# A change to a kernel

A Trainium2 kernel in raw Bass. Each change is traced through the code before it is run; then its result is given, and at the end why.

## The inputs

From the reference program:

~~~python
kernel_name = 'mk_seq_postln_d1_jaxref_r8_d91f28'
~~~

The reference program's inputs, by name, type and shape:

~~~text
L0_attn_x: float32 [8, 512, 256]
L0_attn_w_qkv: float32 [256, 768]
L0_attn_w_out: float32 [256, 256]
L0_ffn_gate_w: float32 [16, 256]
L0_ffn_gate_b: float32 [16]
L0_ffn_w1: float32 [16, 176, 256]
L0_ffn_b1: float32 [16, 176]
L0_ffn_w2: float32 [16, 256, 176]
L0_ffn_b2: float32 [16, 256]
L0_ffn_w3: float32 [16, 176, 256]
L0_ffn_b3: float32 [16, 176]
L0_ffn_ws1: float32 [352, 256]
L0_ffn_bs1: float32 [352]
L0_ffn_ws2: float32 [256, 352]
L0_ffn_bs2: float32 [256]
L0_ffn_ws3: float32 [352, 256]
L0_ffn_bs3: float32 [352]
~~~

## The kernel

This version passes the check below. Parts that the changes do not touch are left out, as marked.

~~~python
from contextlib import ExitStack
import numpy as np
import concourse.bass as bass
from concourse import mybir
P = 128
B, S, D = 8, 512, 256
HEADS, HD = 16, 16
E, H, HS, TOP_K = 16, 176, 352, 6
KD = D // P
QT = S // P
GH = 4
NG = HEADS // GH
# ... lines 13 to 35 left out
ST = 3
HALF = 2
HT_TOK = HALF * P
HALVES = T_ALL // HT_TOK
HC1 = 10
T1 = ST * HC1
# ... lines 42 to 102 left out
PROLOGUE = ["q0", "k0", "q1", "k1", "v0", "v1", "m"]
EPILOGUE = list(BATCH_BEFORE)
WARM_UP, KEEP_WARM = 16, 8
SCATTERS_AT = {(0, 1): 1, (0, 4): 1, (0, 6): 1}
SCATTERS_AT.update({(1, s): 1 for s in (2, 3, 4, 5)})
SCATTERS_AT.update({(2, s): 1 for s in (0, 1, 2, 3, 6, 7)})
SCATTERS_AT.update({(3, s): 2 if s in (2, 4, 6) else 1 for s in range(SUBS)})
SCATTERS_LAST = {(0, s): 1 for s in (1, 2, 3, 4, 5, 6)}
SCATTERS_LAST.update({(1, s): 1 for s in (0, 2, 3, 4, 5)})
SCATTERS_LAST.update({(2, s): 1 for s in (0, 1, 2, 3, 6, 7)})
SCATTERS_LAST.update({(3, 0): 1, (3, 1): 1, (3, 2): 2, (3, 3): 1, (3, 4): 2})
RANK_AT = (0, 0)
SPLIT_BIAS_AT = {(1 + n // 4, 2 * (n % 4)): n for n in range(8)}
ROWS_TILE = 1
FIRST_W_AT = {(0, 4): 0, (1, 0): 1, (1, 4): 2, (2, 0): 3, (2, 6): 4, (3, 2): 5}
EPILOGUE_AT = {2: ("t0", "t1"), 4: ("p0", "p1"), 6: ("x0", "x1"), 8: ("r",), 10: ("d",)}
NORMALIZE_TILE, SOFTMAX_TILE, STORE_X1_TILE, RANK_TILE = 5, 9, 8, 10
SCATTERS_UP_TO_INVERSE = 9
TABLE_TILES = (11, 12, 14)
PADS_FROM = 14
W_ITEMS = ST + E
W_ORDER = (0, 1, 14, 2, 3, 4, 5, 6, 7, 8, 9, 10, 11, 12, 13, 15)
W_ITEM_AT = {2: 6, 4: 7, 6: 8, 9: 9, 12: 10, 14: 11, 16: 12, 18: 13, 20: 14}
W_LOAD_AT = {13: 12, 15: 13, 17: 14}
W_FRONT, W_ON_SP = max(W_ITEM_AT.values()) + 1, min(W_LOAD_AT.values())
LATE_W = W_ITEMS - W_FRONT
LATE_TURNS, END_TURNS = 2, 1
LATE_W_AT = {6 * m + 4 + half: (m, half) for m in range(LATE_W) for half in range(2)}
LATE_LOAD_AT = {6 * m: m for m in range(LATE_W)}
LATE_CHECK = 4
ON_PE = UNROLL * LATE_TURNS
BIAS_LOADS = 4
BIAS_LOAD_AT = {4 * n + 2: n for n in range(BIAS_LOADS)}
END_LOADS = BLOCKS - LAST_BLOCKS - END_TURNS * UNROLL
END_LOAD_AT = {END_LOADS + n: n for n in range(ST + 1)}
END_SPLIT_AT = {END_LOADS + 7 + 2 * i: i for i in range(ST)}
assert END_LOADS >= 4 * (T_ALL // P)
assert all((e - (E - TOP_K)) * T_ALL >= P * (UNROLL * LATE_TURNS + LATE_CHECK) for e in W_ORDER[W_FRONT - ST:])
AFTER_SCORES, AFTER_ATTEND, AFTER_ROUTER, AFTER_RANK, AFTER_TABLES, AFTER_SCATTER = 2, 5, 9, 12, 13, 15
FINAL_ORDER = (10, 0, 1, 11, 2, 3, 12, 4, 5, 13, 6, 7, 14, 8, 9, 15)
# ... lines 143 to 149 stand in the diff
Y_ROWS = P * -(-(T_ALL + P) // (P * Y_PIECES))
GAP, GAP2 = 352, 3160
def fills_of(g, s):
    done = sum(FILLS_OF_SUB[g][:s])
    return tuple(range(done, done + FILLS_OF_SUB[g][s]))
def key_of(stage, g=None):
    return [k for k in MISC if MISC[k] == stage and g in (None, k[0])][0]
def has(b, g, stage):
    first, last = isinstance(b, int) and b == 0, isinstance(b, int) and b == B - 1
    if first and stage in BATCH_BEFORE:
        return False
    return not (last and (stage in NEXT_BATCH or (stage == "m" and g == NG - 1)))
MISC_FIRST = [k for k in MISC if has(0, k[0], MISC[k])]
def fill_of(n, b=1):
    return n % 2, (b - 1) * (len(MISC) // 2) + (n + 1) // 2
def fill_no(b, key):
    if isinstance(b, int) and b == 0:
        return fill_of(len(PROLOGUE) + MISC_FIRST.index(key) + 1)
    keys = list(MISC)
    if isinstance(b, int) and b == B - 1:
        keys = [k for k in keys if has(b, k[0], MISC[k])]
    return fill_of(len(PROLOGUE) + len(MISC_FIRST) + keys.index(key) + 1, b)
FILLS_BEFORE_EPILOGUE = (
    len(PROLOGUE) + len(MISC_FIRST) + (B - 2) * len(MISC) + len([k for k in MISC if has(B - 1, k[0], MISC[k])])
)
assert len(MISC) % 2 == 0
def epilogue_fill(stage):
    return fill_of(FILLS_BEFORE_EPILOGUE + EPILOGUE.index(stage) + 1)
def postln_layer(nc, xT, x, wqk, wv, wo, gw, gb, ws, we, be, b13, b2s, out):
    fp32, f32r, bf16 = mybir.dt.float32, mybir.dt.float32r, mybir.dt.bfloat16
    i32, u32 = mybir.dt.int32, mybir.dt.uint32
    ALU, ACT, AX = mybir.AluOpType, mybir.ActivationFunctionType, mybir.AxisListType
    ctx = ExitStack()
    phase_a = ExitStack()
    phase_b, phase_w, phase_z, phase_l, phase_s = ExitStack(), ExitStack(), ExitStack(), ExitStack(), ExitStack()
    def sem(name):
        return ctx.enter_context(nc.semaphore(name))
    def sb(name, shape, dt=fp32, where=ctx):
        return where.enter_context(nc.sbuf_tensor(name, shape, dt))
    def sa(name, shape, dt=fp32):
        return sb(name, shape, dt, phase_a)
    with ctx:
# ... lines 192 to 254 left out
        before = sa("before", [P, P], bf16)
# ... lines 256 to 287 left out
        late_raw = sb("late_raw", [P, W_COLS], where=phase_l)
        phase_l.close()
        sb("raw_end", [P, 2 * W_COLS - 2 * (2 * KD * P + HB + KD * P + P)])
        hidden = [sb(f"hidden{n}", [P, HT_TOK]) for n in range(2)]
        h_hi = [sb(f"h_hi{n}", [P, HT_TOK], f32r) for n in range(2)]
        h_lo = [sb(f"h_lo{n}", [P, HT_TOK], f32r) for n in range(2)]
        X1T = [sb("x1T_0", [P, 2, KD, HT_TOK], f32r), sb("x1T_1", [P, 2, KD, HT_TOK], f32r, phase_s)]
        w_shared = sb("ws_hi_lo", [P, ST, 2, 6, P], f32r, phase_s)
        W = [w_shared[:, :, n] for n in range(2)]
        phase_s.close()
        bias_tab = sb("bias_tab", [P, E * UP])
        z_sb = [sb(f"z_sb{n}", [P, HALF, D], where=phase_z) for n in range(2)]
        x1T_raw = [sb(f"x1T_raw{n}", [P, KD, HT_TOK], where=phase_z) for n in range(2)]
        phase_z.close()
        y_sb = [sb(f"y_sb{n}", [P, D]) for n in range(4)]
        xb = [sb(f"xb{n}", [P, PAY]) for n in range(4)]
        w_all = sb("we_hi_lo", [P, E, 2, W_COLS], f32r, phase_b)
        w_flat = w_all[:].rearrange("p e n c -> p (e n c)")
        phase_b.close()
        end_raw = sb("end_raw", [P, ST, 6 * P])
        w_end = sb("w_end", [P, ST, 2, 6, P], f32r)
        W_END = [w_end[:, :, n] for n in range(2)]
        X1T_END = [X1T[0], sb("x1T_end", [P, 2, KD, HT_TOK], f32r)]
        fin_x = [sb(f"fin_x{n}", [P, HALF, D]) for n in range(HALVES)]
        fin_z = [sb(f"fin_z{n}", [P, HALF, D]) for n in range(HALVES)]
        fin_y = [sb(f"fin_y{n}", [P, HALF, D]) for n in range(HALVES)]
        x1T_late = [sb(f"x1T_late{n}", [P, KD, HT_TOK]) for n in range(HALVES - HC1 - 1)]
        fin_stats = sb("fin_stats", [P, HALVES, HALF, 6])
        fin_mv = sb("fin_mv", [P, HALVES, HALF, 2])
        fin_var = sb("fin_var", [P, HALVES, HALF])
        fin_rstd = sb("fin_rstd", [P, HALVES, HALF])
        fin_shift = sb("fin_shift", [P, HALVES, HALF])
        psum = ctx.enter_context(nc.psum_tensor("psum", [P, 8, S], fp32))
        st = [psum[:, n, :] for n in range(ST_BANKS)]
        sm = [psum[:, n, :] for n in (2, 4, 5)]
        ov = psum[:, 6, :]
        shared = [psum[:, n, :] for n in (3, 7)]
        shared_late = [psum[:, n, :] for n in (6, 7)]
        PROLOGUE_BANKS = [psum[:, n, :] for n in (2, 0, 1, 3, 6, 7)]
# ... lines 327 to 332 stand in the diff
        w_loaded = sem("w_loaded")
        gw_loaded = sem("gw_loaded")
        xT_loaded = sem("xT_loaded")
        xres_loaded = sem("xres_loaded")
        cleared = sem("cleared")
        ones_set = sem("ones_set")
        consts = sem("consts")
        warm_set = sem("warm_set")
        w_hi_done = sem("w_hi_done")
        w_lo_done = sem("w_lo_done")
        xT_hi_done = sem("xT_hi_done")
        xT_lo_done = sem("xT_lo_done")
        misc_full = [sem(f"misc_full{n}") for n in range(2)]
        misc_free = [sem(f"misc_free{n}") for n in range(2)]
        rest_done = sem("rest_done")
        part_m_done = sem("part_m_done")
        part_l_done = sem("part_l_done")
        stack_loaded = [sem(f"stack_loaded{n}") for n in range(2)]
        sm_full = sem("sm_full")
        sm_free = sem("sm_free")
        shift_step = sem("shift_step")
        shift_loaded = sem("shift_loaded")
        st_full = sem("st_full")
        exp_done = sem("exp_done")
        mask_done = sem("mask_done")
        pv_done = sem("pv_done")
        attn_T_done = sem("attn_T_done")
        rows_full = sem("rows_full")
        rows_used = sem("rows_used")
        recip_done = sem("recip_done")
        t_lo_done = sem("t_lo_done")
        ln_step = sem("ln_step")
        rstd_step = sem("rstd_step")
        x1_done = sem("x1_done")
        x1_stored = sem("x1_stored")
        router_step = sem("router_step")
        router_exp = sem("router_exp")
        rank_step = sem("rank_step")
        index_done = sem("index_done")
# ... lines 372 to 388 left out
        late_w_loaded = sem("late_w_loaded")
        late_w_hi = sem("late_w_hi")
        late_w_lo = sem("late_w_lo")
        x1T_hi_done = sem("x1T_hi_done")
        x1T_lo_done = sem("x1T_lo_done")
        late_loaded = [sem(f"late_loaded{n}") for n in range(len(x1T_late))]
        uv_tile_full = sem("uv_tile_full")
        gated_done = sem("gated_done")
        hidden_done = sem("hidden_done")
        h_hi_done = sem("h_hi_done")
        h_lo_done = sem("h_lo_done")
        down_done = sem("down_done")
        z_done = sem("z_done")
        z_stored = [sem(f"z_stored{n}") for n in range(2)]
        xb_loaded = [sem(f"xb_loaded{n}") for n in range(4)]
        xb_used = sem("xb_used")
        xt_full = sem("xt_full")
        x_hi_done = sem("x_hi_done")
        x_lo_done = sem("x_lo_done")
        uv_full = sem("uv_full")
        silu_done = sem("silu_done")
        hb_done = sem("hb_done")
        ht_full = sem("ht_full")
        hb_hi_done = sem("hb_hi_done")
        hb_lo_done = sem("hb_lo_done")
        hb_ones = sem("hb_ones")
        bias_step = sem("bias_step")
        bias_loaded = sem("bias_loaded")
        combine_done = sem("combine_done")
        y_full = sem("y_full")
        y_out = sem("y_out")
        added = [sem(f"added{n}") for n in range(SUMS)]
        y_set = sem("y_set")
        seeded = sem("seeded")
        tab_loaded = sem("tab_loaded")
        end_loaded = sem("end_loaded")
        end_hi = sem("end_hi")
        end_lo = sem("end_lo")
        fin_loaded = [sem(f"fin_loaded{n}") for n in range(HALVES)]
# ... lines 428 to 433 stand in the diff
        fin_rstd_done = sem("fin_rstd_done")
        fin_shift_done = sem("fin_shift_done")
        fin_done = sem("fin_done")
        out_stored = sem("out_stored")
        block = ctx.enter_context(nc.Block())
        PARTS3 = ((0, 0), (0, 1), (1, 0))
        LAST = B - 1
        STEPS_R = 11
        STORED = 32
        SCATTERS = QT * TOP_K
        TABLE_STEPS = 11
        RANKED = 3
        def x1T_of(hc):
            return x1T_d[hc // 2, :, :, hc % 2 * HT_TOK:hc % 2 * HT_TOK + HT_TOK]
        def raw_x1T(hc):
            if hc < HC1 + 1:
                return x1T_raw[hc % 2], x1T_loaded[hc % 2], 16 * (hc // 2 + 1)
            return x1T_late[hc - HC1 - 1], late_loaded[hc - HC1 - 1], 16
        def x1T_at(hc):
            return (X1T if hc < HC1 + 1 else X1T_END)[hc % 2]
        def weights_at(T):
            return W if T < T1 else W_END
        def rows_of(flat, hc):
            rows = flat[hc * HT_TOK:hc * HT_TOK + HT_TOK]
            return rows.rearrange("(p q) d -> p q d", q=HALF)
        def in_order(src, dst, hc):
            return (src[:].rearrange("p k (t q) -> p k q t", q=HALF), dst.rearrange("p k (q t) -> p k q t", q=HALF))
        def split_x1_of(T):
            return T // ST + 1 if T % ST == 1 and T // ST + 1 < HALVES else None
        def tokens_of(rows, t):
            return rows[t * S:t * S + S].rearrange("(q p) d -> p q d", p=P)
        def settle(eng, passed):
            eng.sem_inc(passed, 1)
        def moved(j0, k):
            return j0 + (k // UNROLL) * UNROLL, k % UNROLL
        def by_blocks(eng, body):
            for turn in range(LATE_TURNS):
                body(UNROLL * turn, turn == 0, False)
            with eng.Fori(0, BLOCKS // UNROLL - LATE_TURNS - END_TURNS) as turn:
                body(UNROLL * turn + LATE_TURNS * UNROLL, False, False)
            for turn in range(BLOCKS // UNROLL - END_TURNS, BLOCKS // UNROLL):
                body(UNROLL * turn, False, False)
            body(BLOCKS - LAST_BLOCKS, False, True)
        def adds_by_turns(eng, body):
            a_turn = 16 * (UNROLL // SUMS)
            for turn in range(LATE_TURNS):
                body(UNROLL * turn, a_turn * turn, turn == 0, False)
            with eng.Fori(0, BLOCKS // UNROLL - LATE_TURNS - END_TURNS) as turn:
                body(UNROLL * turn + LATE_TURNS * UNROLL, a_turn * turn + a_turn * LATE_TURNS, False, False)
            for turn in range(BLOCKS // UNROLL - END_TURNS, BLOCKS // UNROLL):
                body(UNROLL * turn, a_turn * turn, False, False)
            body(BLOCKS - LAST_BLOCKS, a_turn * (BLOCKS // UNROLL), False, True)
        def blocks_of(last):
# ... lines 487 to 494 stand in the diff
            sp.dma_start(xT_raw[:], xT[0]).then_inc(xT_loaded, 16)
            sp.dma_start(wv_raw, wv).then_inc(w_loaded, 16)
            sp.dma_start(wo_raw, wo).then_inc(w_loaded, 16)
            sp.dma_start(gw_raw[:], gw).then_inc(gw_loaded, 16)
            sp.dma_start(gate_b[:], gb).then_inc(gw_loaded, 16)
            def load_stack(nb, par, half):
                stacks = ((stack_q[par], Q_BLOCKS), (stack_k[par], K_BLOCKS))
                for n, part in ((0, 0), (1, 0), (0, 1), (0, 2), (1, 1), (1, 2)):
                    tile = 2 * half + n
                    if nb == 0 and tile == K_BY_ACT and part == 0:
                        continue
                    bank, count = fill_of(tile + 1) if nb == 0 else fill_no(nb - 1, key_of(QK[tile]))
                    ready, value = ((misc_free[bank], count), (part_m_done, 4 * nb + tile + 1),
                                    (part_l_done, 4 * nb + tile + 1))[part]
                    dst, blocks = stacks[n]
                    sp.wait_ge(ready, value)
                    for j in range(len(blocks)):
                        if blocks[j] == part:
                            sp.dma_start(
                                dst[j:STACK:STACK // HD, half * HEADS // 2:(half + 1) * HEADS // 2, :],
                                parts[n][part][:, half, :]).then_inc(stack_loaded[half], 16)
            def load_shift(G, par, gpar, g):
                sp.wait_ge(shift_step, 3 * G + 3)
                for j in range(SHIFT_ROWS):
                    sp.dma_start(
                        stack_q[par][STACK + j:STACK + j + 1, GH * g:GH * g + GH, :], shift_parts[gpar][j][:]
                    ).then_inc(shift_loaded, 16)
            def set_third_sum(piece):
                rows = y_d[Y_ROWS * piece:min(Y_ROWS * piece + Y_ROWS, T_ALL + P)]
                sp.dma_start(rows.rearrange("(q p) d -> p q d", p=P),
                             pad_block[:, 0:D].unsqueeze(1).to_broadcast([P, rows.shape[0] // P, D])).then_inc(y_set, 16)
            def iteration(b, par):
                last = isinstance(b, int) and b == LAST
                first = isinstance(b, int) and b == 0
                if last:
                    load_first_chunk()
                    load_w(2)
                if not last:
                    if not first:
# ... lines 534 to 606 left out
            def load_blocks(j0, first, last):
# ... lines 608 to 612 left out
                if first:
# ... lines 614 to 616 left out
                    sp.wait_ge(x1T_lo_done, HC1 + 1)
# ... lines 618 to 622 left out
            def load_final(i, src, dst):
                sp.dma_start(dst[i][:], rows_of(src, i)).then_inc((fin_third_loaded if src is y_d else fin_loaded)[i], 16)
            def store_final(k):
                i = FINAL_ORDER[k]
                sp.wait_ge(fin_done, k + 1)
                sp.dma_start(rows_of(out, i), fin_x[i][:]).then_inc(out_stored, 16)
# ... lines 629 to 638 left out
            late = T_ALL + P - HC1 * HT_TOK
            sp.dma_start(z_d[HC1 * HT_TOK:T_ALL + P].rearrange("(q p) d -> p q d", p=P),
# ... lines 641 to 654 left out
            for hc in range(HC1 + 2, HALVES):
                load_x1T(hc)
            for n, src, dst in ((0, x1_d, fin_x), (1, z_d, fin_z), (2, y_d, fin_y)):
# ... lines 658 to 660 left out
            for i in FINAL_ORDER[FINAL_FIRST:]:
                load_final(i, x1_d, fin_x)
                load_final(i, z_d, fin_z)
                load_final(i, y_d, fin_y)
# ... lines 665 to 668 left out
        def _(pe):
# ... lines 670 to 771 left out
            def misc_stage(b, g, stage, bank, tp=0):
# ... lines 773 to 775 left out
                elif stage[0] == "v":
                    project_v(misc, full, int(stage[1]))
                elif stage == "m":
                    transpose_max(misc, full, 4 * b + (g + 1), (g + 1) % 2)
                elif stage[0] == "t":
# ... lines 781 to 783 left out
                elif stage[0] == "p":
                    project_out(misc, full, b - 1, int(stage[1]))
                elif stage[0] == "x":
# ... lines 787 to 789 left out
                elif stage == "r":
# ... lines 791 to 834 left out
            for G in range(2):
                for f in range(FILLS):
                    scores_for_max(G, 0, G, f)
                    if (G, f) == (1, 1):
                        for bank in range(2):
                            pe.wait_ge(misc_free[bank], 3)
                        transpose_max(*fill(fill_of(len(PROLOGUE))), 0, 0)
            pe.wait_ge(ones_set, 2)
            pe.wait_ge(w_lo_done, 4)
            for b in range(B):
                iteration(b, b % 2)
            def epilogue(t):
                if t == 0:
                    for kt in (1, 2, 3):
                        attend(NG * B - 1, LAST % 2, NG - 1, kt)
                if t == ROWS_TILE:
                    transpose_out(NG * B - 1)
                for stage in EPILOGUE_AT.get(t, ()):
                    misc_stage(B, 0, stage, fill(epilogue_fill(stage), shared_late), LAST % 2)
            def shared_up(T):
                t, hc, n = T % ST, T // ST, bank_of(T)
                if T < ST:
                    pe.wait_ge(wt_lo, t + 1)
                if T1 <= T < T1 + ST:
                    pe.wait_ge(end_lo, t + 1)
                if t == 0:
                    pe.wait_ge(x1T_lo_done, hc + 1)
                if T in (T1, T1 + 1):
                    pe.wait_ge(hb_done, BLOCKS - 1 + T - T1)
                elif T >= 2:
                    pe.wait_ge(hidden_done, T - 1)
                src = x1T_at(hc)
                for i in range(2):
                    last = three_pass(uv_ps[n][:, i * HT_TOK:(i + 1) * HT_TOK],
                                      lambda a, k: weights_at(T)[a][:, t, 2 * i + k, :],
                                      lambda b, k: src[:, b, k, :])
                last.then_inc(uv_tile_full, 1)
            def shared_down(T):
                t, hc, n = T % ST, T // ST, bank_of(T)
# ... lines 874 to 885 stand in the diff
            def block_tables():
                pe.wait_ge(table_step, TABLE_STEPS)
                nc.tensor.transpose(tables_ps[0:4, 0:P], of_block[:], ident[:])
                for q in range(2):
                    last = nc.tensor.matmul(tables_ps[:, P + q * P:2 * P + q * P],
                                            expert_of[:, q:q + 1].to_broadcast([P, P]), ident[:], start=True, stop=True)
                last.then_inc(blocks_full, 1)
            def x_rows(j0, k):
                pe.wait_ge(xb_loaded[k % 4], 4 * j0 + 16 * (k // 4 + 1))
                for d in range(KD):
                    last = nc.tensor.transpose(xt_ps[k % 2][:, d * P:d * P + P], xb[k % 4][:, d * P:d * P + P], ident[:])
                last.then_inc(xt_full, 1)
            def block_up(j0, k, e, at, first):
                uv = uv_ps[k % 2][:, 0:UP]
                if not (first and k < 2):
                    pe.wait_ge(hb_done, j0 + (k - 1))
                pe.wait_ge(x_lo_done, j0 + (k + 1))
                on_pe = isinstance(j0, int) and j0 < ON_PE
                if not on_pe:
                    pe.wait_ge(seeded, j0 + (k + 1 - ON_PE))
                else:
                    nc.tensor.matmul(uv, one_expert[:, bass.ds(e, 1)].to_broadcast([BIAS_ROWS, P]), bias_parts[:],
                                     start=True, stop=False)
                for d in range(KD):
                    for a, b in PARTS3:
                        last = nc.tensor.matmul(uv, (xb_hi, xb_lo)[a][k % 2][:, d, :],
                                                w_flat[:, bass.ds(at + b * W_COLS + d * UP, UP)],
                                                start=False, stop=d == KD - 1 and (a, b) == PARTS3[-1],
                                                skip_group_check=not on_pe)
                last.then_inc(uv_full, 1)
            def block_hT(j0, k, early):
                pe.wait_ge(hb_done, j0 + (k + 1))
                if not (early and k < 2):
                    pe.wait_ge(hb_lo_done, j0 + (k - 1))
                elif k == 0:
                    pe.wait_ge(hb_ones, 4)
                nc.tensor.transpose(ht_ps[k % 2][:, 0:P], hb[k % 2][:, 0:P], ident[:])
                nc.tensor.transpose(ht_ps[k % 2][:, P:2 * P],
                                    hb[k % 2][:, P:HB], ident[:]).then_inc(ht_full, 1)
            def block_down(j0, k, at, early):
# ... lines 926 to 928 left out
                elif k == 0:
                    pe.wait_ge(z_done, HC1)
                y = y_ps[k % 2][:, 0:D]
# ... lines 932 to 964 left out
            for T in range(T1):
# ... lines 966 to 971 left out
            shared_down(T1 - 2)
            shared_down(T1 - 1)
# ... lines 974 to 983 left out
            shared_up(T1)
            block_hT(end, k, False)
            block_down(end, k - 1, earlier[0], False)
            shared_up(T1 + 1)
            block_down(end, k, earlier[1], False)
            for T in range(T1 + 2, T_SH):
# ... lines 990 to 994 left out
        def _(act):
# ... lines 996 to 1027 left out
            def misc_stage(b, g, stage, no, misc=None):
# ... lines 1029 to 1045 left out
                elif stage[0] == "v":
# ... lines 1047 to 1049 left out
                elif stage == "m":
# ... lines 1051 to 1057 left out
                elif stage[0] == "t":
# ... lines 1059 to 1062 left out
                elif stage[0] == "x":
# ... lines 1064 to 1077 left out
            def split_x1(hc):
                src, loaded, value = raw_x1T(hc)
                act.wait_ge(loaded, value)
                if hc >= 2 and hc != HC1 + 1:
# ... lines 1082 to 1141 left out
            def high(T):
# ... lines 1143 to 1145 left out
                copy(h_hi[bank_of(T)][:], hidden[bank_of(T)][:]).then_inc(h_hi_done, 1)
# ... lines 1147 to 1167 left out
            def weigh(j0, k, adds, early):
# ... lines 1169 to 1172 left out
                elif k == 0:
                    for n in range(2):
                        act.wait_ge(z_stored[n], 16 * (HC1 // 2))
                nc.scalar.activation(y_sb[k % 4][:], y_ps[k % 2][:, 0:D], ACT.Copy,
                                     scale=combine[:, k:k + 1]).then_inc(y_out, 1)
            def load_late_w(m):
                if m == 0:
                    act.wait_ge(down_done, T1)
# ... lines 1181 to 1188 left out
            def load_end(n):
                if n < ST:
                    act.dma_start(end_raw[:, n], ws[n]).then_inc(end_loaded, 16)
                else:
                    act.dma_start(x1T_late[0][:], x1T_of(HC1 + 1)).then_inc(late_loaded[0], 16)
# ... lines 1194 to 1244 left out
            def normalized(m):
                i = FINAL_ORDER[m]
                act.wait_ge(fin_shift_done, [first <= m for first, _ in FINAL_GROUPS].count(True))
                for q in range(HALF):
                    last = nc.scalar.activation(fin_x[i][:, q, :], fin_x[i][:, q, :], ACT.Identity,
# ... lines 1250 to 1267 left out
            for T in range(T1):
# ... lines 1269 to 1273 left out
                if T % ST == ST - 1 and T // ST + 3 < HC1 + 1:
# ... lines 1275 to 1288 left out
            high(T1 - 1)
            store_z(HC1 - 2)
            store_z(HC1 - 1)
# ... lines 1292 to 1300 left out
            silu(T1)
            high_h(end, k, False)
            weigh(end, k - 1, adds, False)
            silu(T1 + 1)
            high(T1)
            split_x1(HC1 + 1)
            weigh(end, k, adds, False)
            for T in range(T1 + 2, T_SH):
# ... lines 1309 to 1312 left out
                if T >= FINAL_FROM + NORMALIZED_BEHIND:
                    normalized(T - FINAL_FROM - NORMALIZED_BEHIND)
            high(T_SH - 1)
            for m in range(T_SH - FINAL_FROM - NORMALIZED_BEHIND, HALVES):
                normalized(m)
        @block.vector
        def _(dve):
# ... lines 1320 to 1356 left out
            def misc_stage(b, tp, stage, no):
                t = b - 1
                if stage[0] == "p":
# ... lines 1360 to 1366 left out
                    nc.vector.tensor_tensor(x1p[tp][:, 2 * f:2 * f + 2, 0:D],
                                            banks_of(b)[bank].rearrange("p (q d) -> p q d", q=2),
                                            x_res[:, 2 * f:2 * f + 2, :], ALU.add).then_inc(misc_free[bank], 1)
# ... lines 1370 to 1382 left out
            def split_shift(G, gpar, no, step):
# ... lines 1384 to 1387 left out
                elif step == 1:
# ... lines 1389 to 1404 left out
            def route(t, tp, no, part):
                base = STEPS_R * t
                if part == 0:
# ... lines 1408 to 1411 left out
                    nc.vector.tensor_tensor(logits[:], rows[:, :, 0:E], logit_lo[:], ALU.add).then_inc(
                        misc_free[no[0]], 1)
                elif part == 1:
# ... lines 1415 to 1419 left out
                elif part == 2:
# ... lines 1421 to 1427 left out
                elif part == 3:
                    dve.wait_ge(router_step, base + 6)
                    nc.vector.tensor_tensor(biased[:, :, 0:E], gate[:],
                                            gate_b[:].unsqueeze(1).to_broadcast([P, QT, E]),
                                            ALU.add).then_inc(router_step, 1)
# ... lines 1433 to 1437 left out
                else:
# ... lines 1439 to 1444 left out
                    if not (isinstance(t, int) and t < 2):
                        ids = x1p[tp][:, :, ID_COL:ID_COL + 1].bitcast(i32)
                        nc.vector.tensor_scalar(ids, ids, 2 * S, None, ALU.add)
# ... lines 1448 to 1451 left out
            def rank(t, tp, no):
# ... lines 1453 to 1455 left out
                nc.vector.tensor_tensor(place[:], full[:, 0:QT * E].rearrange("p (q e) -> p q e", q=QT),
                                        carry[:].unsqueeze(1).to_broadcast([P, QT, E]), ALU.add).then_inc(rank_step, 1)
                dve.wait_ge(rank_step, RANKED * t + 1)
                nc.vector.tensor_tensor(carry[:], full[:, QT * E:QT * E + E], carry[:], ALU.add).then_inc(
# ... lines 1460 to 1469 left out
            def expert_rows(no):
# ... lines 1471 to 1477 left out
                nc.vector.tensor_scalar(skip[:], n_blocks[:], -float(P), float(CAP), ALU.mult, ALU.add).then_inc(
                    table_step, 1)
                settle(dve, passed_dve)
                nc.vector.tensor_tensor_scan(last_block[:], scan_ones[:], n_blocks[:], 0.0, ALU.mult,
                                             ALU.add).then_inc(table_step, 1)
            def block_rows():
# ... lines 1484 to 1495 left out
                nc.vector.scalar_tensor_tensor(of_block[:, 0:2], block_no[:], float(P), skipped_rows[:], ALU.mult,
                                               ALU.add).then_inc(table_step, 1)
# ... lines 1498 to 1613 left out
            def hide(T):
                n = bank_of(T)
                dve.wait_ge(gated_done, T + 1)
                nc.vector.scalar_tensor_tensor(hidden[n][:], uv_ps[n][:, HT_TOK:2 * HT_TOK],
                                               bias[:, 1, T % ST:T % ST + 1], hidden[n][:], ALU.add,
                                               ALU.mult).then_inc(hidden_done, 1)
            def low(T):
                dve.wait_ge(h_hi_done, T + 1)
                n = bank_of(T)
                nc.vector.tensor_tensor(h_lo[n][:], hidden[n][:], h_hi[n][:].bitcast(fp32),
                                        ALU.subtract).then_inc(h_lo_done, 1)
            def shared_out(hc):
# ... lines 1626 to 1628 left out
                nc.vector.tensor_tensor(z_sb[hc % 2][:], y_ps[hc % 2].rearrange("p (q d) -> p q d", q=HALF),
                                        b2_rows[:].unsqueeze(1).to_broadcast([P, HALF, D]), ALU.add).then_inc(z_done, 1)
            def low_x(j0, k, early):
                dve.wait_ge(x_hi_done, j0 + (k + 1))
                nc.vector.tensor_tensor(xb_lo[k % 2][:], xt_ps[k % 2][:, 0:D].rearrange("p (d t) -> p d t", d=KD),
                                        xb_hi[k % 2][:].bitcast(fp32), ALU.subtract).then_inc(x_lo_done, 1)
            def low_h(j0, k):
                dve.wait_ge(hb_hi_done, j0 + (k + 1))
                nc.vector.tensor_tensor(hb_lo[k % 2][:], ht_ps[k % 2][:, 0:P], hb_hi[k % 2][:, 0, :].bitcast(fp32),
                                        ALU.subtract)
                nc.vector.tensor_tensor(hb_hi[k % 2][PACK:PACK + HR, 1, :], ht_ps[k % 2][0:HR, P:2 * P],
                                        hb_hi[k % 2][0:HR, 1, :].bitcast(fp32), ALU.subtract).then_inc(hb_lo_done, 1)
            def weights_of(j0, k):
                nc.vector.scalar_tensor_tensor(pick[:, k % 4, :], expert_no[:], block_e[:, bass.ds(j0 + k, 1)],
                                               xb[k % 4][:, D:ID_COL], ALU.is_equal, ALU.mult,
                                               accum_out=combine[:, k:k + 1]).then_inc(combine_done, 1)
                nc.vector.tensor_copy(tokens[:, k:k + 1], xb[k % 4][:, ID_COL:ID_COL + 1].bitcast(u32)).then_inc(
                    xb_used, 1)
            def block_hide(j0, k):
                dve.wait_ge(silu_done, j0 + (k + 1))
                nc.vector.tensor_tensor(hb[k % 2][:, 0:H], uv_ps[k % 2][:, H:2 * H], hb[k % 2][:, 0:H], ALU.mult).then_inc(
                    hb_done, 1)
            def low_end_w(i):
                dve.wait_ge(end_hi, i + 1)
                nc.vector.tensor_tensor(W_END[1][:, i], end_raw[:, i].rearrange("p (s n) -> p s n", s=6),
                                        W_END[0][:, i].bitcast(fp32), ALU.subtract).then_inc(end_lo, 1)
            def split_late_w(m, half):
                e = W_ORDER[W_FRONT - ST + m]
                cols = slice(W2_AT * half, W_COLS if half else W2_AT)
                dve.wait_ge(late_w_hi, 2 * m + half + 1)
                nc.vector.tensor_tensor(w_all[:, e, 1, cols], late_raw[:, cols], w_all[:, e, 0, cols].bitcast(fp32),
                                        ALU.subtract).then_inc(late_w_lo, 1)
            def blocks(j0, first, last):
                for k in range(blocks_of(last)):
                    block_hide(j0, k)
                    if not (first and k < 1):
                        low_h(*moved(j0, k - 1))
                    if not (last and k >= LAST_BLOCKS - 2):
                        low_x(*moved(j0, k + 2), first)
                        weights_of(*moved(j0, k + 2))
                    if isinstance(j0, int) and j0 + k in LATE_W_AT:
                        split_late_w(*LATE_W_AT[j0 + k])
                    if isinstance(j0, int) and j0 + k in END_SPLIT_AT:
                        low_end_w(END_SPLIT_AT[j0 + k])
# ... lines 1673 to 1684 stand in the diff
                    last = nc.vector.bn_stats(fin_stats[:, m, q, :], fin_x[i][:, q, :])
                last.then_inc(fin_stats_done, 1)
                dve.wait_ge(fin_stats_done, m + 1)
                settle(dve, passed_dve)
                for q in range(HALF):
                    last = nc.vector.bn_aggr(fin_mv[:, m, q, :], fin_stats[:, m, q, :])
                last.then_inc(fin_mv_done, 1)
                for first, end in FINAL_GROUPS:
                    if m == end - 1:
                        units = slice(first, end)
                        dve.wait_ge(fin_mv_done, m + 1)
                        nc.vector.tensor_scalar(fin_var[:, units, :], fin_mv[:, units, :, 1], EPS, None,
                                                ALU.add).then_inc(fin_var_done, 1)
            def final_shift(k):
                units = slice(*FINAL_GROUPS[k])
                dve.wait_ge(fin_rstd_done, k + 1)
                nc.vector.scalar_tensor_tensor(fin_shift[:, units, :], fin_mv[:, units, :, 0], -1.0,
                                               fin_rstd[:, units, :], ALU.mult, ALU.mult).then_inc(fin_shift_done, 1)
            def low_t(stage):
                no, k = epilogue_fill(stage), int(stage[1])
                dve.wait_ge(misc_free[no[0]], no[1])
                nc.vector.tensor_tensor(t_lo[:, k, :], t_raw[:, k, :], t_hi[:, k, :].bitcast(fp32),
                                        ALU.subtract).then_inc(t_lo_done, 1)
            for T in range(T1):
                for stage in EPILOGUE_AT.get(T - 1, ()):
                    if stage[0] in "tx":
                        low_t(stage)
                hide(T)
                if T >= 1:
                    low(T - 1)
                if split_x1_of(T) is not None:
                    low_x1(split_x1_of(T))
                if T in W_ITEM_AT:
                    split_w(W_ITEM_AT[T])
                if T >= 5 and (T - 5) % ST == 0:
                    shared_out((T - 5) // ST)
                epilogue(T)
            low(T1 - 1)
            shared_out(HC1 - 1)
            for k in range(2):
# ... lines 1725 to 1728 left out
            hide(T1)
            low_h(end, k)
            hide(T1 + 1)
            low(T1)
            low_x1(HC1 + 1)
            for T in range(T1 + 2, FINAL_FROM + HALVES):
                if T < T_SH:
                    hide(T)
                if T - 1 < DVE_LOW_UP_TO:
# ... lines 1738 to 1740 left out
                m = T - FINAL_FROM
# ... lines 1742 to 1748 left out
        def _(pool):
# ... lines 1750 to 1771 left out
            def inverse_std(ready, step, c):
# ... lines 1773 to 1775 left out
                nc.gpsimd.tensor_scalar(var_eps[:, tiles], mean_var[:, tiles, 1], EPS, None, ALU.add).then_inc(
# ... lines 1777 to 1802 left out
            def split_bias(step, masks):
# ... lines 1804 to 1810 left out
                elif step == 1:
                    nc.gpsimd.tensor_tensor(rest_rows, raw, bias_parts[:], ALU.subtract).then_inc(bias_step, 1)
                elif step == 2:
                    nc.gpsimd.tensor_copy(bias_parts[32:64, :], bias_rest[32:64, 0:UP]).then_inc(bias_step, 1)
                elif step == 3:
                    nc.gpsimd.tensor_copy(bias_parts[64:96, :], bias_rest[64:96, 0:UP]).then_inc(bias_step, 1)
                elif step == 4:
                    nc.gpsimd.tensor_tensor(bias_raw[64:96, 0:UP], bias_rest[64:96, 0:UP], bias_parts[64:96, :],
                                            ALU.subtract).then_inc(bias_step, 1)
                elif step == 5:
                    nc.gpsimd.tensor_copy(bias_parts[64:96, :], bias_raw[64:96, 0:UP]).then_inc(bias_step, 1)
                elif step == 6:
                    nc.gpsimd.tensor_tensor(one_expert[:], ident_bf[0:BIAS_ROWS, 0:E], ident_bf[0:BIAS_ROWS, 32:32 + E],
                                            ALU.add).then_inc(bias_step, 1)
                else:
                    nc.gpsimd.tensor_tensor(one_expert[:], one_expert[:], ident_bf[0:BIAS_ROWS, 64:64 + E],
                                            ALU.add).then_inc(bias_step, 1)
# ... lines 1828 to 1864 left out
            nc.gpsimd.iota(block_no[:], pattern=[[P, 2]], base=0, channel_multiplier=1,
                           allow_small_or_imprecise_dtypes=True).then_inc(consts, 1)
            nc.gpsimd.iota(expert_no[:], pattern=[[1, E]], base=0, channel_multiplier=0,
                           allow_small_or_imprecise_dtypes=True).then_inc(consts, 1)
            for tile in range(4):
                last_part(0, tile)
            split_x(1)
            for b in range(B):
                iteration(b, b % 2)
            def low(T):
                pool.wait_ge(h_hi_done, T + 1)
                n = bank_of(T)
                nc.gpsimd.tensor_tensor(h_lo[n][:], hidden[n][:], h_hi[n][:].bitcast(fp32),
                                        ALU.subtract).then_inc(h_lo_done, 1)
            def bias_rows():
                pool.wait_ge(wt_lo, W_FRONT)
                for n in range(2):
                    pool.wait_ge(scattered[n], 16 * SCATTERS * (B // 2))
                for n in range(2):
                    nc.gpsimd.memset(hb[n][:, H:H + 1], 1.0).then_inc(hb_ones, 1)
                    nc.gpsimd.memset(hb[n][:, H + 1:HB], 0.0).then_inc(hb_ones, 1)
            def add_rows(j0, k, adds, early):
                pool.wait_ge(y_out, j0 + (k + 1))
                if not (early and k < SUMS):
                    pool.wait_ge(added[k % SUMS], adds + 16 * (k // SUMS))
                elif k == 0:
                    pool.wait_ge(x1_stored, STORED * (B + 1))
                    pool.wait_ge(z_set, 32)
                elif k == 1:
                    for n in range(2):
                        pool.wait_ge(z_stored[n], 16 * (HC1 // 2))
                else:
                    pool.wait_ge(y_set, 16 * Y_PIECES)
                settle(pool, passed_pool)
                nc.gpsimd.indirect_dma_start(
                    out=(x1_d, z_d, y_d)[k % SUMS][:, :], out_offset=bass.IndirectOffsetOnAxis(ap=tokens[:, k:k + 1], axis=0),
                    in_=y_sb[k % 4][:], in_offset=None, compute_op=ALU.add).then_inc(added[k % SUMS], 16)
            def blocks(j0, adds, first, last):
                for k in range(blocks_of(last)):
                    add_rows(j0, k, adds, first)
# ... lines 1905 to 1911 stand in the diff
                scatter(LAST - 1, 1 - LAST % 2, n)
            for n in range(SCATTERS):
                scatter(LAST, LAST % 2, n)
            bias_rows()
            adds_by_turns(pool, blocks)
            def final_inverse(k):
                first, end = FINAL_GROUPS[k]
                units = slice(first, end)
                pool.wait_ge(fin_var_done, k + 1)
                nc.gpsimd.tensor_tensor(fin_rstd[:, units, :], fin_var[:, units, :],
                                        half_neg[:, 0:HALF * (end - first)].rearrange("p (m q) -> p m q", q=HALF),
                                        ALU.pow).then_inc(fin_rstd_done, 1)
            for T in range(DVE_LOW_UP_TO, FINAL_FROM + HALVES):
                m = T - FINAL_FROM
                if T < T_SH:
                    low(T)
                if m == 0:
                    final_sum(0)
                    final_sum(1)
                for k, (_, end) in enumerate(FINAL_GROUPS):
                    if m == end:
                        final_inverse(k)
                if m + 2 < HALVES:
                    final_sum(m + 2)
            final_inverse(len(FINAL_GROUPS) - 1)
def laid_out(i):
    f = {k: np.asarray(v) for k, v in i.items()}
    x = f["L0_attn_x"]
    wqkv = f["L0_attn_w_qkv"].reshape(KD, P, 3, 2, HEADS // 2, HD)
    wqk = wqkv[:, :, 0:2].transpose(1, 0, 3, 2, 5, 4).reshape(P, KD * 4 * P)
    wv = f["L0_attn_w_qkv"].reshape(KD, P, 3, D)[:, :, 2].transpose(1, 0, 2).reshape(P, KD * D)
    ws = np.zeros((ST, P, 6, P), np.float32)
    b13 = np.zeros((P, 2, ST), np.float32)
    padded = np.zeros((ST * P, D), np.float32)
    for n, (w, bias) in enumerate((("L0_ffn_ws1", "L0_ffn_bs1"), ("L0_ffn_ws3", "L0_ffn_bs3"))):
        padded[0:HS] = f[w]
        ws[:, :, 2 * n:2 * n + 2, :] = padded.reshape(ST, P, KD, P).transpose(0, 3, 2, 1)
        column = np.zeros(ST * P, np.float32)
        column[0:HS] = f[bias]
        b13[:, n, :] = column.reshape(ST, P).T
    padded[0:HS] = f["L0_ffn_ws2"].T
    ws[:, :, 4:6, :] = padded.reshape(ST, P, KD, P)
    we = np.zeros((E, P, W_COLS), np.float32)
    for n, name in enumerate(("L0_ffn_w1", "L0_ffn_w3")):
        w = f[name].transpose(0, 2, 1).reshape(E, KD, P, H)
        for k in range(KD):
            we[:, :, k * UP + n * H:k * UP + n * H + H] = w[:, k]
    w2 = f["L0_ffn_w2"].transpose(0, 2, 1)
    we[:, :, W2_AT:W2_AT + D] = w2[:, 0:P]
    for row in (0, PACK):
        we[:, row:row + HR, W2_AT + D:W_COLS] = w2[:, P:H]
    we[:, HR, W2_AT + D:W_COLS] = f["L0_ffn_b2"]
    return {
        "xT": np.concatenate([x, x[:1]]).reshape(B + 1, S, KD, P).transpose(0, 3, 2, 1),
        "x": x.reshape(B, QT, P, D).transpose(0, 2, 1, 3),
        "wqk": wqk,
        "wv": wv,
        "wo": f["L0_attn_w_out"].reshape(KD, P, D).transpose(1, 0, 2).reshape(P, KD * D),
        "gw": f["L0_ffn_gate_w"].T.reshape(KD, P, E).transpose(1, 0, 2),
        "gb": np.broadcast_to(f["L0_ffn_gate_b"], (P, E)),
        "ws": ws,
# ... lines 1973 to 1990 left out
~~~

## The check

Each version is built for the chip and then run in the instruction-level simulator with its race detector on. The run must end, and the outputs must be finite and agree with the reference within bounds. A version can fail by a data race, a semaphore race, a deadlock, NaN or inf, wrong values, a read of memory that it has not written, or a refusal by the build. The simulator fills memory that was never written with NaN and refuses most reads of bytes that still belong to an earlier tile.

## Change 1, to the kernel above

~~~diff
--- before.py
+++ after.py
@@ -143,7 +143,7 @@
 FINAL_FIRST = 2
 FINAL_GROUPS = ((0, 4), (4, 8), (8, 12), (12, 14), (14, 16))
 NORMALIZED_BEHIND = 6
-FINAL_FROM = DVE_LOW_UP_TO = T1 + 6
+FINAL_FROM, DVE_LOW_UP_TO = T1 + 8, T1 + 6
 SPLIT_FIRST_X1_AT = (3, 4)
 CLEARED, CONSTS = 11, 14
 Y_PIECES = B - 1
@@ -327,6 +327,7 @@
         uv_ps = [psum[:, n, :] for n in range(2)]
         y_ps = [psum[:, 4 + n, :] for n in range(2)]
         xt_ps = [psum[:, n, :] for n in (2, 6)]
+        z_late_ps = [psum[:, n, :] for n in (5, 4, 2, 6, 3, 7)]
         ht_ps = [psum[:, n, :] for n in (3, 7)]
         tables_ps = psum[:, 3, :]
         wqk_loaded = sem("wqk_loaded")
@@ -428,6 +429,7 @@
         fin_third_loaded = [sem(f"fin_third_loaded{n}") for n in range(HALVES)]
         fin_sum = sem("fin_sum")
         fin_third = sem("fin_third")
+        fin_two = sem("fin_two")
         fin_stats_done = sem("fin_stats_done")
         fin_mv_done = sem("fin_mv_done")
         fin_var_done = sem("fin_var_done")
@@ -487,8 +489,8 @@
             return LAST_BLOCKS if last else UNROLL
         def bank_of(T):
             return (T + (T >= T1)) % 2
-        def sum_of(hc):
-            return (hc + (hc >= HC1)) % 2
+        def z_of(hc):
+            return y_ps[hc % 2] if hc < HC1 else z_late_ps[hc - HC1]
         @block.sync
         def _(sp):
             sp.dma_start(wqk_raw, wqk).then_inc(wqk_loaded, 16)
@@ -874,12 +876,12 @@
                 pe.wait_ge(h_lo_done, T + 1)
                 if t == 0 and hc in (HC1, HC1 + 1):
                     pe.wait_ge(y_out, BLOCKS - 1 + hc - HC1)
-                elif t == 0 and hc >= 2:
+                elif t == 0 and 2 <= hc < HC1:
                     pe.wait_ge(z_done, hc - 1)
                 for j in range(HALF):
                     for m, (a, b) in enumerate(PARTS3):
                         last = nc.tensor.matmul(
-                            y_ps[sum_of(hc)][:, j * D:j * D + D], (h_hi, h_lo)[a][n][:, j * P:j * P + P],
+                            z_of(hc)[:, j * D:j * D + D], (h_hi, h_lo)[a][n][:, j * P:j * P + P],
                             weights_at(T)[b][:, t, 4:6, :].rearrange("p d n -> p (d n)"),
                             start=t == 0 and j == 0 and m == 0, stop=t == ST - 1 and m == 2, skip_group_check=True)
                 last.then_inc(down_done, 1)
@@ -1673,12 +1675,13 @@
             def final_stats(m):
                 i = FINAL_ORDER[m]
                 dve.wait_ge(fin_sum, m + 1)
-                dve.wait_ge(fin_third_loaded[i], 16)
-                nc.vector.tensor_tensor(fin_x[i][:], fin_x[i][:], fin_y[i][:], ALU.add).then_inc(fin_third, 1)
-                dve.wait_ge(fin_third, m + 1)
+                if m % 2 == 0:
+                    dve.wait_ge(fin_third_loaded[i], 16)
+                    nc.vector.tensor_tensor(fin_x[i][:], fin_x[i][:], fin_y[i][:], ALU.add).then_inc(fin_third, 1)
+                    dve.wait_ge(fin_third, m // 2 + 1)
                 if i >= HC1:
                     dve.wait_ge(down_done, ST * (i + 1))
-                    nc.vector.tensor_tensor(fin_x[i][:], y_ps[sum_of(i)].rearrange("p (q d) -> p q d", q=HALF), fin_x[i][:],
+                    nc.vector.tensor_tensor(fin_x[i][:], z_of(i).rearrange("p (q d) -> p q d", q=HALF), fin_x[i][:],
                                             ALU.add).then_inc(z_done, 1)
                     dve.wait_ge(z_done, i + 1)
                 for q in range(HALF):
@@ -1905,7 +1908,13 @@
             def final_sum(m):
                 i = FINAL_ORDER[m]
                 pool.wait_ge(fin_loaded[i], 32)
-                nc.gpsimd.tensor_tensor(fin_x[i][:], fin_x[i][:], fin_z[i][:], ALU.add).then_inc(fin_sum, 1)
+                if m % 2 == 0:
+                    nc.gpsimd.tensor_tensor(fin_x[i][:], fin_x[i][:], fin_z[i][:], ALU.add).then_inc(fin_sum, 1)
+                else:
+                    nc.gpsimd.tensor_tensor(fin_x[i][:], fin_x[i][:], fin_z[i][:], ALU.add).then_inc(fin_two, 1)
+                    pool.wait_ge(fin_third_loaded[i], 16)
+                    pool.wait_ge(fin_two, m // 2 + 1)
+                    nc.gpsimd.tensor_tensor(fin_x[i][:], fin_x[i][:], fin_y[i][:], ALU.add).then_inc(fin_sum, 1)
             for n in range(SCATTERS):
                 if n == SCATTERS_UP_TO_INVERSE:
                     inverse_std(ln_step, rstd_step, LAST)
~~~

### Trace

1. The diff, hunk by hunk.
- Constants: `FINAL_FROM` becomes T1 + 8 and `DVE_LOW_UP_TO` stays T1 + 6. T1 = ST * HC1 = 30, so these are 38 and 36; both were 36.
- PSUM: `z_late_ps` names banks 5, 4, 2, 6, 3, 7.
- Semaphore `fin_two` is new.
- `sum_of` goes and `z_of` comes. For hc < 10 it gives `y_ps[hc % 2]` (banks 4, 5); for hc 10 to 15 it gives the six late banks.
- `shared_down`: the `z_done` wait now covers only 2 <= hc < 10, and the matmul output is `z_of(hc)`.
- `final_stats`: DVE adds `fin_y` only for even m, with `fin_third` counted by m // 2 + 1; it reads `z_of(i)`.
- `final_sum`: for odd m, Pool does both additions, with `fin_two` between them and `fin_sum` after the second.

2. Banks of the late sums. The old `sum_of(10)` was 1 (bank 5) and `sum_of(11)` was 0 (bank 4). The new list starts with 5, 4, so those two are unchanged, under `pe.wait_ge(y_out, BLOCKS - 1 + hc - HC1)`. The remaining chunks take bank 2 (hc 12), 6 (13), 3 (14) and 7 (15). The `z_done` wait is gone for them. Do earlier tenants still read those banks?

3. Banks 2 and 6 were `xt_ps`. Their readers are ACT's high copy and DVE's `low_x`, which waits on `x_hi_done`. PE waits `x_lo_done` at `j0 + (k + 1)` in each `block_up`, before the matmuls that lead to `hb_done`. PE's `shared_up(31)` waits `hb_done` at BLOCKS, so every block's up product is behind it. Banks 2 and 6 are free well before hc 12.

4. Banks 3 and 7 were `ht_ps`. `low_h` waits `hb_hi_done`, reads `ht_ps` and increments `hb_lo_done`. The body of `block_down` is partly left out, but hc 11 waits `y_out` at BLOCKS, and the last `y_out` comes from ACT reading the output of the last `block_down`, whose operand is what `low_h` writes. On that data dependence, hc 14 and 15 write after the readers. The earlier names on these banks (`PROLOGUE_BANKS`, `shared`, `shared_late`, `tables_ps`) belong to the prologue, attention, epilogue and table work, before the blocks.

5. Accumulation in the new banks. The flags stay `start=t == 0 and j == 0 and m == 0`. The Trainium skill's PSUM page says that `first_mm` clears the bits over the whole 2 KiB bank. So j = 1 finds clear bits and overwrites its columns at t = 0, and adds later. One group per bank, so this is sound. Each late bank is written by one late chunk only, so no later writer needs the removed `z_done` wait. `z_done` on DVE: `FINAL_ORDER` holds 10, 11, 12, 13, 14, 15 in ascending order at m = 0, 3, 6, 9, 12, 15, so `i + 1` = 11 to 16 matches ten from `shared_out` plus one each.

6. `final_stats` counts. Even m = 0, 2, 4 gives `fin_third` waits of 1, 2, 3, one increment each. For odd m the third term must already be in `fin_x`, and `fin_sum` for odd m is raised only by the second Pool addition. The intended count is one `fin_sum` per m, matching `fin_sum >= m + 1`. `fin_two` for m = 1, 3, 5 is awaited at 1, 2, 3, one each. This holds if each `final_sum(m)` runs exactly once, in order.

7. Does each run exactly once? The Pool loop is printed and has no hunk: `for T in range(DVE_LOW_UP_TO, FINAL_FROM + HALVES)` with `m = T - FINAL_FROM`. T_ALL = 4096 gives HALVES = 16 (16 entries in `FINAL_ORDER`). The range is now 36 to 53. Before, the range started at FINAL_FROM and m started at 0; now it starts at -2.
- T = 36, m = -2: `low(36)`; `if m == 0` is false; no group end matches; `if m + 2 < HALVES` is 0 < 16, so `final_sum(0)` runs.
- T = 37, m = -1: `low(37)`, then `final_sum(1)`.
- T = 38, m = 0: `low(38)`, then the `m == 0` branch runs `final_sum(0)` and `final_sum(1)` again, then `final_sum(2)`.
- T = 39, m = 1: `final_sum(3)`. At T = 51, m = 13: `final_sum(15)`, the last.
So `final_sum(0)` and `final_sum(1)` each run twice, and no guard on m >= 0 stands in the loop.

8. What the repetition does to chunk 10 (m = 0). The first `final_sum(0)` adds `fin_z[10]` into `fin_x[10]` and sets `fin_sum` to 1. DVE's `final_stats(0)` passes `dve.wait_ge(fin_sum, m + 1)` at 1, waits `fin_third_loaded[10]`, and reads and writes `fin_x[10]`, then adds the PSUM chunk and takes statistics. The second Pool `final_sum(0)` waits only `fin_loaded[10] >= 32`, long met, and also reads and writes `fin_x[10]`. Is there an edge between the two? Pool's intervening waits are `h_hi_done` in `low`, `fin_loaded` and `fin_third_loaded` from DMA, and its own `fin_two`. None follows DVE's final additions on chunk 10, and DVE waits for no later `fin_sum` before those additions. Two engines write the same SBUF bytes unordered.

9. The same for m = 1 (chunk 0). First pass: `fin_two` = 1, `fin_sum` = 2. Second pass: `fin_sum` becomes 3 from the repeated m = 0, `fin_two` becomes 2, but `pool.wait_ge(fin_two, m // 2 + 1)` is still 1 and already met, so the repeated second addition does not wait for the repeated first. DVE's `final_stats(1)` passes at `fin_sum` 2 and reads `fin_x[0]` in `bn_stats`, with Pool rewriting it. `fin_sum` then runs two ahead: `final_stats(2)` waits 3, which the repeated `final_sum(0)` supplies before `final_sum(2)` has begun, so chunk 1 is also touched by DVE and Pool without order. `fin_two` likewise runs one ahead for m = 3 onward.

10. The remaining places. ACT's `normalized` starts at T = 38 + 6 = 44, and its tail starts at T_SH - 44, so each m runs once. The low split stays disjoint: DVE takes `low(T - 1)` below 36 and Pool takes 36 up. No wait is left short, since the counts are too large rather than too small, so no hang appears. DVE's lines that call `final_stats` are left out, and the fault does not rest on how they guard negative m, since the printed waits order nothing against the second pass.

11. Weighing. The banks and the `z_done` removal close. The unguarded Pool loop, now starting at m = -2, repeats `final_sum(0)` and `final_sum(1)`. Even a lucky order would double the `fin_z` term and give wrong values, but the race detector meets the unordered Pool and DVE accesses to `fin_x` before any comparison with the reference. A data race is forecast, with wrong values as the second reading.

Verdict before the run: it fails with a data race (chance of passing: 3 in 100).

### Result

The version failed with a data race.

~~~text
RaceCondition: Single-core race (core 0)
READ(fin_x10) without proper synchronization with prior op WRITE(fin_x10) which is DVE instruction #2278, but this READ is only synchronized with DVE instructions through #2276.
Prior Instruction I-16618 : DVE TensorTensor wait:S[down_done]>=33 out=[dt.float32@fin_x10_set:[[512, 128], [1, 512]]] in=[dt.float32@psum_set+2560:[[4096, 128], [1, 512]], dt.float32@fin_x10_set:[[512, 128], [1, 512]]] op=AluOpType.add  update:S[z_done]++1
Current Instruction I-18384 :  PL TensorTensor wait:S[fin_loaded10]>=32 out=[dt.float32@fin_x10_set:[[512, 128], [1, 512]]] in=[dt.float32@fin_x10_set:[[512, 128], [1, 512]], dt.float32@fin_z10_set:[[512, 128], [1, 512]]] op=AluOpType.add  update:S[fin_sum]++1
~~~

## Trying a fix

Step 8 found it: the prior DVE write to `fin_x10` (`down_done` >= 33, `psum_set+2560`, bank 5) is chunk 10's PSUM addition; the current Pool read (`fin_loaded10` >= 32) is the repeated `final_sum(0)`. Only the `m == 0` block must go: T = 36 and 37 already supply both sums.

~~~diff
--- before.py
+++ after.py
@@ -1935,7 +1935,4 @@
                 if T < T_SH:
                     low(T)
-                if m == 0:
-                    final_sum(0)
-                    final_sum(1)
                 for k, (_, end) in enumerate(FINAL_GROUPS):
                     if m == end:
~~~

With m running from -2 to 15, `final_sum(m + 2)` runs once for each of 0 to 15, so `fin_sum` ends at 16 and `fin_two` at 8, matching their waits. Sums 0 and 1 come no earlier than before the change, which speaks against a new deadlock. The remaining risk is a fault the first race hid: the reused banks 2, 6, 3 and 7, or the left-out DVE loop lines. Both look sound. Chance of passing: 90 in 100.

The patched version passed the check.

The run confirms that removing the starter clears the race and that the shifted loop passes; the patched version was not run on a chip. The patch cures the fault and gives up no part of the change. A guard `0 <= m` on the steady line would also leave one call per m. That the sums come no earlier does not by itself speak against a deadlock: sum 1 now waits behind `low(37)`, and a later producer can cause one. The passing run shows that none arose. "Both look sound" was partly a guess where it covers left-out DVE lines.

## Why change 1 failed

The rule, from the code and the message: a Pool access to a chunk of `fin_x` that is meant to follow a DVE write of that chunk must be ordered after it, by a wait on that write or on something that itself comes after the write. Nothing orders the repeated Pool sum so. In the base kernel both constants were equal, so the starter ran first and the steady line began at `final_sum(2)`: each sum ran once. A chip would be harmed too: the Trainium skill's architecture page calls engines independent processors whose unsynchronized access to the same memory is a real hazard, and `fin_z` could be added twice (not run).

The trace in hindsight. Step 7 decided it, running the printed loop from its negative start; step 8 named the very pair the message reports. Steps 3, 4 and 10 leaned partly on left-out lines: ACT's copies, the body of `block_down`, the value of `T_SH` and the DVE calls of `final_stats`. The patched version keeps the six late banks, the narrowed `z_done` wait and the even/odd split, which settles those doubts for the simulator. The effects that step 9 lists come from the same starter and are absent from the patched version.

To carry over. When a change separates two loop constants that were equal, run the loop's first trips with the new offset, negative values included, and check that a start-up branch such as `if m == 0` does not repeat work the steady line has already issued.
